# A change to a kernel

A Trainium2 kernel in raw Bass. Each change is traced through the code before it is run; then its result is given, and at the end why.

## The inputs

From the reference program:

~~~python
kernel_name = 'mk_adaln_ffn_d1_seqx_r4_6805c0'
~~~

The reference program's inputs, by name, type and shape:

~~~text
x: float32 [128, 64, 1024]
itok_B_78_3631: int32 [128]
L0_cond_log_dt: float32 [64]
L0_cond_C: float32 [64, 64, 2]
L0_cond_log_A_real: float32 [64, 64]
L0_cond_A_imag: float32 [64, 64]
L0_cond_D: float32 [64]
L0_ffn_router_weight: float32 [64, 1024]
L0_ffn_router_bias: float32 [64]
L0_ffn_expert_bias: float32 [64, 1024]
~~~

## The kernel

This version passes the check below. Parts that the changes do not touch are left out, as marked.

~~~python
from contextlib import ExitStack
import numpy as np
import concourse.bass as bass
from concourse import mybir
F32 = mybir.dt.float32
F32R = mybir.dt.float32r
# ... lines 7 to 12 stand in the diff
NC = L // P
HALF = NC // 2
G = H // 2
UNROLL = 4
HB = 2 * UNROLL
NI, NA = 64, L // 64
NJ = NI + 2 * NA
ROW = P + L
ROUND = 1.5 * 2.0 ** 23
# ... lines 22 to 27 left out
def inverse_two_pi_parts():
    x = 1.0 / (2.0 * np.pi)
    c1 = np.round(x * 2 ** 14) / 2 ** 14
    c2 = np.round((x - c1) * 2 ** 26) / 2 ** 26
    return float(c1), float(c2), float(x - c1 - c2)
def build(nc, x, x_rev, lens, modes, d_skip, router, router_bias, expert_bias, steps, offsets, l_index,
          identity, out):
    ctx = ExitStack()
    with ctx:
        def sb(name, shape, dt=F32):
            return ctx.enter_context(nc.sbuf_tensor(name, shape, dt))
        def ps(name, shape):
# ... lines 40 to 54 stand in the diff
        len_f = sb("len_f", [P, B])
        l_idx = sb("l_idx", [P, NC])
        rwt = sb("rwt", [P, NC, E])
        rbias = sb("rbias", [P, 1])
        ebt = sb("ebt", [P, L])
        ebt_hi = sb("ebt_hi", [P, L], F32R)
        ebt_lo = sb("ebt_lo", [P, L], F32R)
# ... lines 62 to 68 stand in the diff
        escore = sb("escore", [P, 2, E])
        esum = sb("esum", [P, 2])
        rsum = sb("rsum", [P, 2])
        dropped = sb("dropped", [P, 2, E])
        kept = sb("kept", [P, 2, E])
        weight2 = sb("weight2", [P, 2, 2, E])
        weight_t = sb("weight_t", [P, 2 * B], F32R)
        md = sb("md", [P, 5, H])
        dsk = sb("dsk", [1, H])
        st = sb("st", [P, NJ])
        off = sb("off", [P, NJ])
        cx = sb("cx", [P, 24, H])
        qx = sb("qx", [P, 6, H])
        cb_hi = sb("cb_hi", [P, H], F32R)
        ci = sb("ci", [P, 2, H], I32)
        turn_hi = sb("turn_hi", [P, H])
        turn_lo = sb("turn_lo", [P, H])
        decay = sb("decay", [P, H])
        coef_own = sb("coef_own", [P, H])
        coef_oth = sb("coef_oth", [P, H])
        ph = sb("ph", [P, HB, NJ])
        ph_int = sb("ph_int", [P, HB, NJ])
        ph_lo = sb("ph_lo", [P, HB, NJ])
        dec = sb("dec", [P, HB, NI + NA])
        sn = sb("sn", [P, HB, NJ])
        ex = sb("ex", [P, HB, NI + NA])
        w_own = sb("w_own", [P, HB, NA])
# ... lines 96 to 103 stand in the diff
        bias_p = ps("bias_p", [P, 2, 2, 2 * B])
        logit_p = bank_t[:, 0:256]
        weight_p = bank_t[:, 256:512]
# ... lines 107 to 117 stand in the diff
        steps_loaded = sem("steps_loaded")
        consts_loaded = sem("consts_loaded")
        zeros_made = sem("zeros_made")
        pad_written = sem("pad_written")
        filter_written = sem("filter_written")
        const_step = sem("const_step")
        const_hi = sem("const_hi")
        mask_ready = sem("mask_ready")
# ... lines 126 to 129 left out
        head_dve = sem("head_dve")
        head_act = sem("head_act")
        tab_pool = sem("tab_pool")
        tab_dve = sem("tab_dve")
# ... lines 134 to 142 stand in the diff
        z_half = sem("z_half")
# ... lines 144 to 150 stand in the diff
        drop_done = sem("drop_done")
        kept_step = sem("kept_step")
# ... lines 153 to 156 left out
        expert_hi_ready = sem("expert_hi_ready")
        expert_lo_ready = sem("expert_lo_ready")
# ... lines 159 to 161 left out
        mixed = sem("mixed")
        final = sem("final")
        last_final = sem("last_final")
        block = ctx.enter_context(nc.Block())
        def run(eng, group, last):
            for g in range(UNROLL):
                group(g, 0, g)
            with eng.Fori(1, G // UNROLL - 1, 1) as it:
                for k in range(UNROLL):
                    group(it * UNROLL + k, it, k)
            for g in range(G - UNROLL, last):
                group(g, g // UNROLL, g % UNROLL)
        def bias_in(g, half):
            if isinstance(g, int) and g >= G - 2 and half == 1:
                return y[g % 2][:, :, :].rearrange("p (t q j) b -> p t q (j b)", t=2, q=2)
            return bias_p[:, :, :, :]
        def there(g):
            return 0 <= g < G if isinstance(g, int) else True
# ... lines 180 to 188 stand in the diff
            sp.dma_start(rwt[:, :, :], router).then_inc(consts_loaded, 16)
            sp.dma_start(rbias[:, :], router_bias).then_inc(consts_loaded, 16)
            sp.dma_start(ebt[:, :], expert_bias).then_inc(consts_loaded, 16)
            sp.dma_start(ident[:, :], identity).then_inc(consts_loaded, 16)
            sp.dma_start(us[1][:, :, :, :], x_rev[1]).then_inc(u_loaded[1], 16)
# ... lines 194 to 242 stand in the diff
            nc.gpsimd.memset(ones[:, :].bitcast(F32), 1.0).then_inc(zeros_made, 1)
            def tables(nb, c0=0, c1=HB, done=tab_pool):
                n = c1 - c0
                hs = slice(c0, c1) if isinstance(nb, int) and nb == 0 else bass.ts(nb, HB)
                if not (isinstance(nb, int) and nb == 0):
                    pool.wait_ge(tab_dve, 10 * nb)
                def along_steps(a, width=NJ):
                    return a[:, hs].unsqueeze(2).broadcast_to([P, n, width])
                def for_channels(a, width=NJ):
                    return a[:, 0:width].unsqueeze(1).broadcast_to([P, n, width])
                nc.gpsimd.tensor_tensor(ph[:, c0:c1, :], along_steps(turn_hi), for_channels(st), ALU.mult)\
                  .then_inc(done, 1)
                nc.gpsimd.tensor_tensor(ph_lo[:, c0:c1, :], along_steps(turn_lo), for_channels(st), ALU.mult)\
                  .then_inc(done, 1)
                pool.wait_ge(done, 4 * nb + 1)
                nc.gpsimd.tensor_tensor(ph[:, c0:c1, :], ph[:, c0:c1, :], for_channels(off), ALU.add)\
# ... lines 259 to 274 stand in the diff
                nc.gpsimd.tensor_tensor(o, a, b, op).then_inc(quotient_step, 1)
            pool.wait_ge(modes_loaded, 16)
# ... lines 277 to 284 left out
            step(5, q[2], q[2], q[3], ALU.subtract)
            step(6, q[4], c_im, are, ALU.mult)
            step(7, q[5], c_re, aim, ALU.mult)
            step(8, q[4], q[4], q[5], ALU.add)
# ... lines 289 to 311 stand in the diff
                act.wait_ge(u_loaded[k % 2], 32 * it + 16 * (k // 2) + 16)
                if not (isinstance(g, int) and g < 2):
                    act.wait_ge(conv_half, 4 * g - 4)
# ... lines 315 to 336 stand in the diff
            act.wait_ge(const_hi, 3)
            nc.scalar.activation(cx[:, 10, :], cx[:, 9, :], ACT.Sin, scale=TWO_PI).then_inc(const_hi, 1)
            nc.scalar.activation(cx[:, 11, :], cx[:, 9, :], ACT.Sin, scale=TWO_PI / 2).then_inc(const_hi, 1)
            act.wait_ge(head_pool, 4)
            nc.scalar.activation(ex[:, 0:2, :], dec[:, 0:2, :], ACT.Exp).then_inc(head_act, 1)
# ... lines 342 to 381 stand in the diff
                        ins = nc.scalar.activation(escore[:, j, :], token[:, j, :], ACT.Exp,
                                                   bias=neg_max[:, j:j + 1], accum_out=esum[:, j:j + 1])
# ... lines 384 to 389 stand in the diff
            steps_done = [0]
            def link(ins, behind=0):
                steps_done[0] += 1
                ins.then_inc(const_step, 1)
# ... lines 394 to 396 left out
            def ts(o, a, s1, s2, op0, op1, behind=0):
                link(nc.vector.tensor_scalar(o, a, s1, s2, op0, op1), behind)
            def stt(o, a, s, b, op0, op1, behind=0):
                link(nc.vector.scalar_tensor_tensor(o, a, s, b, op0, op1), behind)
            steady = (tab_pool, tab_dve, tab_act)
            head = (head_pool, head_dve, head_act)
            def reduce_phases(nb, c0, c1, from_pool, done, from_act, steps):
                t, whole, low = (a[:, c0:c1, :] for a in (ph, ph_int, ph_lo))
                for n in steps:
                    if n == 0:
                        dve.wait_ge(from_pool, 4 * nb + 3)
                    else:
                        dve.wait_ge(done, 10 * nb + n)
                    if n in (0, 3):
                        ins = nc.vector.tensor_scalar(whole, t, ROUND, ROUND, ALU.add, ALU.subtract)
                    elif n in (1, 4):
                        ins = nc.vector.tensor_tensor(t, t, whole, ALU.subtract)
                    else:
                        ins = nc.vector.tensor_tensor(t, t, low, ALU.add)
                    ins.then_inc(done, 1)
            def make_tables(nb, c0, c1, from_pool, done, from_act):
                n = c1 - c0
                hs = slice(c0, c1) if isinstance(nb, int) and nb == 0 else bass.ts(nb, HB)
                dve.wait_ge(from_act, 2 * nb + 2)
                if not (isinstance(nb, int) and nb == 0):
                    dve.wait_ge(filter_mm, UNROLL * nb)
                nc.vector.tensor_tensor(tab_v[:, c0:c1, :], sn[:, c0:c1, 0:NI], ex[:, c0:c1, 0:NI], ALU.mult)\
                  .then_inc(done, 1)
                nc.vector.tensor_tensor(w_own[:, c0:c1, :], sn[:, c0:c1, NI:NI + NA],
                                        coef_own[:, hs].unsqueeze(2).broadcast_to([P, n, NA]), ALU.mult)\
                  .then_inc(done, 1)
                nc.vector.tensor_tensor(w_oth[:, c0:c1, :], sn[:, c0:c1, NI + NA:NJ],
                                        coef_oth[:, hs].unsqueeze(2).broadcast_to([P, n, NA]), ALU.mult)\
                  .then_inc(done, 1)
                dve.wait_ge(done, 10 * nb + 8)
                nc.vector.tensor_tensor(w_own[:, c0:c1, :], w_own[:, c0:c1, :], w_oth[:, c0:c1, :], ALU.add)\
                  .then_inc(done, 1)
                dve.wait_ge(done, 10 * nb + 9)
# ... lines 435 to 460 left out
            dve.sem_inc(exps_ready, 1)
            tt(c[0], aim, dt, ALU.mult)
            dve.sem_inc(const_hi, 1)
            stt(decay[:, :], are, -1.0, dt, ALU.mult, ALU.mult)
            c1, c2, c3 = inverse_two_pi_parts()
# ... lines 466 to 482 left out
            ts(c[5], bh, c2, None, ALU.mult, ALU.bypass)
            tt(c[3], c[3], c[5], ALU.add, behind=1)
            stt(q, q, EXP_SERIES[2], rest, ALU.add, ALU.mult, behind=1)
            ts(turn_hi[:, :], c[3], ROUND18, ROUND18, ALU.add, ALU.subtract, behind=1)
            stt(q, q, EXP_SERIES[3], rest, ALU.add, ALU.mult, behind=1)
            tt(c[2], c[2], turn_hi[:, :], ALU.subtract, behind=1)
# ... lines 489 to 497 left out
            dve.sem_inc(turns_ready, 1)
            tt(c[8], turn_hi[:, :], turn_lo[:, :], ALU.add, behind=1)
            stt(c[18], two_k, -1.0, c[18], ALU.add, ALU.add, behind=1)
            ts(c[7], c[8], ROUND, ROUND, ALU.add, ALU.subtract)
            tt(c[9], c[8], c[7], ALU.subtract)
            dve.sem_inc(const_hi, 1)
# ... lines 504 to 507 left out
            reduce_phases(0, 0, 2, *head, steps=(0,))
# ... lines 509 to 511 left out
            reduce_phases(0, 0, 2, *head, steps=(1,))
            tt(c[20], c[19], c[17], ALU.mult, behind=1)
            reduce_phases(0, 0, 2, *head, steps=(2,))
            tt(c[5], c[6], c[21], ALU.mult, behind=1)
            reduce_phases(0, 0, 2, *head, steps=(3,))
            tt(c[20], c[20], c[18], ALU.add, behind=1)
            reduce_phases(0, 0, 2, *head, steps=(4,))
# ... lines 519 to 521 left out
            tt(coef_own[0:N, :], cx[0:N, 3, :], cx[0:N, 5, :], ALU.add, behind=1)
            stt(coef_own[N:P, :], cx[N:P, 3, :], -1.0, cx[N:P, 5, :], ALU.mult, ALU.subtract, behind=1)
# ... lines 524 to 531 stand in the diff
                                        u_hi[k % 2][:, :, :, :].bitcast(F32), ALU.subtract)\
                  .then_inc(u_lo_ready, 1)
# ... lines 534 to 550 stand in the diff
                nc.vector.tensor_scalar(neg_max[:, :], top8[:, :, 0], -1.0, None, ALU.mult, ALU.bypass)\
                  .then_inc(max_step, 1)
                for j in range(2):
# ... lines 554 to 559 stand in the diff
                nc.vector.scalar_tensor_tensor(kept[:, :, :], dropped[:, :, :], LOWEST, escore[:, :, :],
                                               ALU.is_equal, ALU.mult).then_inc(kept_step, 1)
                dve.wait_ge(kept_step, 2 * g + 2)
                if not (isinstance(g, int) and g == 0):
                    dve.wait_ge(weight_mm, g)
                nc.vector.tensor_tensor(weight2[:, :, :, :], kept[:, :, :].unsqueeze(2).broadcast_to([P, 2, 2, E]),
                                        rsum[:, :].unsqueeze(2).unsqueeze(3).broadcast_to([P, 2, 2, E]), ALU.mult)\
                  .then_inc(weights_ready, 1)
            def low_weights(g):
                dve.wait_ge(weight_hi_ready, g + 1)
                nc.vector.tensor_tensor(weight_t[E:P, :], weight_p[E:P, :], weight_t[E:P, :].bitcast(F32),
                                        ALU.subtract).then_inc(weight_t_ready, 1)
            def scale(g, k, half):
                dve.wait_ge(wsum_mm, g + 1)
                zv = zs[k % 4][:, half * HALF:(half + 1) * HALF, :, :].rearrange("p c j b -> p c (j b)")
                nc.vector.tensor_tensor(zv, zv, wsum_p.unsqueeze(1).broadcast_to([P, HALF, 2 * B]), ALU.mult)\
                  .then_inc(scaled, 1)
            def mix(g, k, half):
                cs = slice(half * HALF, (half + 1) * HALF)
                dve.wait_ge(scaled, 2 * g + half + 1)
                dve.wait_ge(bias_mm, 2 * g + half + 1)
                zv = zs[k % 4][:, cs, :, :].rearrange("p (q t) j b -> p q t (j b)", t=2)
                nc.vector.tensor_tensor(zv, zv, bias_in(g, half).rearrange("p t q n -> p q t n"), ALU.add)\
# ... lines 583 to 657 stand in the diff
        def _(pe):
            def filters_of(g, it, k):
                if isinstance(g, int) and g == 0:
                    pe.wait_ge(head_dve, 10)
                else:
                    pe.wait_ge(tab_dve, 10 * (it + k // UNROLL) + 10)
                    pe.wait_ge(k_copied, g)
                if not (isinstance(g, int) and g < 4):
                    pe.wait_ge(scaled, 2 * g - 6)
                for j in range(2):
                    hb = 2 * (k % UNROLL) + j
                    ins = nc.tensor.matmul(filter_p[:, j * NI:(j + 1) * NI], tab_w[:, hb, :], tab_v[:, hb, :],
                                           start=True, stop=True)
# ... lines 671 to 696 stand in the diff
                        ins = nc.tensor.matmul(logit_p[odd * E:(odd + 1) * E, :], rwt[:, 2 * q + odd, :],
                                               zs[k % 4][:, 2 * q + odd, :, :], start=(q == 0),
                                               stop=(q == NC // 2 - 1))
                ins.then_inc(logits_mm, 1)
            def tokens(g):
                pe.wait_ge(logit_t_ready, g + 1)
                for j in range(2):
                    ins = nc.tensor.transpose(token_p[:, j * P:(j + 1) * P], logit_t[:, j * B:(j + 1) * B],
                                              ident[:, :])
                ins.then_inc(token_mm, 1)
            def weights(g):
                pe.wait_ge(weights_ready, g + 1)
                if not (isinstance(g, int) and g == 0):
                    pe.wait_ge(weight_t_ready, g)
                for j in range(2):
                    ins = nc.tensor.transpose(weight_p[:, j * B:(j + 1) * B],
                                              weight2[:, j, :, :].rearrange("p t e -> p (t e)"), ident[:, :])
                ins.then_inc(weight_mm, 1)
            def weight_sums(g):
                if not (isinstance(g, int) and g == 0):
                    pe.wait_ge(scaled, 2 * g)
                pe.wait_ge(k_copied, min(g + 4, G) if isinstance(g, int) else g + 4)
                pe.wait_ge(weight_t_ready, g + 1)
                nc.tensor.matmul(wsum_p, ones[:, :], weight_t[:, :], start=True, stop=True)\
                  .then_inc(wsum_mm, 1)
            def bias(g, half):
                if isinstance(g, int) and g == 0 and half == 0:
                    pe.wait_ge(expert_lo_ready, 1)
                if isinstance(g, int) and g >= G - 2 and half == 1:
                    pe.wait_ge(z_half, 4 * G)
                elif not (isinstance(g, int) and g == 0 and half == 0):
                    pe.wait_ge(mixed, 2 * g + half)
                for q in range(2):
                    for odd in range(2):
                        cols = bass.ts(4 * half + 2 * q + odd, P)
                        nc.tensor.matmul(bias_in(g, half)[:, odd, q, :], ebt_hi[:, cols], weight_t[:, :],
                                         start=True, stop=False)
                        ins = nc.tensor.matmul(bias_in(g, half)[:, odd, q, :], ebt_lo[:, cols], weight_t[:, :],
# ... lines 735 to 750 stand in the diff
                    tokens(g - 1)
                if there(g - 2):
                    bias(g - 2, 1)
                convolve(g, it, k, 1, 0)
                if there(g + 2):
                    filters_of(g + 2, it, k + 2)
                convolve(g, it, k, 1, 1)
# ... lines 758 to 767 stand in the diff
            bias(G - 1, 0)
            bias(G - 1, 1)
def kernel(x, itok_B_78_3631, L0_cond_log_dt, L0_cond_C, L0_cond_log_A_real, L0_cond_A_imag, L0_cond_D,
# ... lines 771 to 780 left out
    modes = np.stack([np.broadcast_to(log_dt, (P, H)), twice(log_a), twice(a_im), twice(c_in[:, :, 0]),
                      twice(c_in[:, :, 1])], axis=1)
    steps = np.concatenate([np.arange(NI), NI * np.arange(NA), NI * np.arange(NA)])
    cosine_first = np.repeat([0.25, 0.0], N)[:, None]
    offsets = np.concatenate([np.broadcast_to(cosine_first, (P, NI + NA)),
                              np.broadcast_to(0.25 - cosine_first, (P, NA))], axis=1)
    by_group = x.reshape(B, G, 2, NC, P).transpose(1, 4, 3, 2, 0)
    sent = {
        "x": by_group.reshape(G, P, 2 * L),
        "x_rev": by_group[:, ::-1].reshape(G, P, 2 * L),
        "lens": np.broadcast_to(length, (P, B)),
        "modes": modes,
        "d_skip": d.reshape(1, H),
        "router": rw.reshape(E, NC, P).transpose(2, 1, 0),
        "router_bias": np.concatenate([rb, np.zeros(E, rb.dtype)]).reshape(P, 1),
        "expert_bias": np.concatenate([eb, eb], axis=0),
        "steps": np.broadcast_to(steps, (P, NJ)).astype(f32),
        "offsets": offsets.astype(f32),
        "l_index": (np.arange(P)[:, None] + P * np.arange(NC)[None, :]).astype(f32),
# ... lines 800 to 803 left out
    aps = {name: nc.dram_tensor(f"in_{name}", a.shape, mybir.dt.from_np(a.dtype), kind="ExternalInput").ap()
           for name, a in sent.items()}
    out = nc.dram_tensor("out_dram", (G, P, 2 * L), F32, kind="ExternalOutput").ap()
# ... lines 807 to 809 left out
    return got.reshape(G, P, NC, 2, B).transpose(4, 0, 3, 2, 1).reshape(B, H, L)
~~~

## The check

Each version is built for the chip and then run in the instruction-level simulator with its race detector on. The run must end, and the outputs must be finite and agree with the reference within bounds. A version can fail by a data race, a semaphore race, a deadlock, NaN or inf, wrong values, a read of memory that it has not written, or a refusal by the build. The simulator fills memory that was never written with NaN and refuses most reads of bytes that still belong to an earlier tile.

## Change 1, to the kernel above

~~~diff
--- before.py
+++ after.py
@@ -7,6 +7,7 @@
 I32 = mybir.dt.int32
 ALU = mybir.AluOpType
 ACT = mybir.ActivationFunctionType
+AXIS = mybir.AxisListType
 P = 128
 B, H, L = 128, 64, 1024
 N, E, TOP = 64, 64, 8
@@ -40,15 +41,12 @@
             return ctx.enter_context(nc.psum_tensor(name, shape, F32))
         def sem(name):
             return ctx.enter_context(nc.semaphore(name))
-        filters = nc.dram_tensor("filters", [H, ROW], F32, kind="Internal").ap()
-        toeplitz = bass.AP(filters.tensor, filters.offset + 1, [[ROW, H], [1, P], [1, L]])
-        xs = [sb(f"xs{i}", [P, NC, 2, B]) for i in range(2)]
+        filters = nc.dram_tensor("filters", [H * 2, ROW], F32, kind="Internal").ap()
+        toeplitz = bass.AP(filters.tensor, filters.offset + 1, [[2 * ROW, H], [1, P], [ROW, 2], [1, L]])
         us = [sb(f"us{i}", [P, NC, 2, B]) for i in range(2)]
         u_hi = [sb(f"u_hi{i}", [P, NC, 2, B], F32R) for i in range(2)]
         u_lo = [sb(f"u_lo{i}", [P, NC, 2, B], F32R) for i in range(2)]
-        toe = [sb(f"toe{i}", [P, L]) for i in range(4)]
-        toe_hi = [sb(f"toe_hi{i}", [P, L], F32R) for i in range(2)]
-        toe_lo = [sb(f"toe_lo{i}", [P, L], F32R) for i in range(2)]
+        toe = [sb(f"toe{i}", [P, 2, L], F32R) for i in range(4)]
         zs = [sb(f"zs{i}", [P, NC, 2, B]) for i in range(4)]
         mask = sb("mask", [P, NC, B])
         len_i = sb("len_i", [P, B], I32)
@@ -62,7 +60,6 @@
         ident = sb("ident", [P, P])
         ones = sb("ones", [P, P], F32R)
         logit_t = sb("logit_t", [P, 2 * B])
-        halves = sb("halves", [P, 2, 2, E])
         token = sb("token", [P, 2, E])
         top8 = sb("top8", [P, 2, TOP])
         neg_max = sb("neg_max", [P, 2])
@@ -96,8 +93,9 @@
         w_oth = sb("w_oth", [P, HB, NA])
         tab_v = sb("tab_v", [P, HB, NI])
         tab_w = sb("tab_w", [P, HB, NA])
-        k_sb = sb("k_sb", [NA, 2, NI])
-        zeros = sb("zeros", [H, P])
+        k_full = sb("k_full", [NA, 2, NI])
+        k_parts = sb("k_parts", [NA, 2, 2, NI], F32R)
+        zeros = sb("zeros", [H * 2, P])
         y = [ps(f"y{i}", [P, NC, B]) for i in range(2)]
         bank_t = ps("bank_t", [P, 512])
         bank_s = ps("bank_s", [P, 512])
@@ -107,11 +105,10 @@
         token_p = bank_t[:, 0:256]
         wsum_p = bank_s[:, 0:256]
         filter_p = bank_s[0:NA, 256:384]
-        x_loaded = [sem(f"x_loaded{i}") for i in range(2)]
+        x_added = [sem(f"x_added{i}") for i in range(4)]
+        x_last_loaded = sem("x_last_loaded")
         u_loaded = [sem(f"u_loaded{i}") for i in range(2)]
         first_loaded = sem("first_loaded")
-        first_hi_ready = sem("first_hi_ready")
-        first_lo_ready = sem("first_lo_ready")
         toe_loaded = [sem(f"toe_loaded{i}") for i in range(4)]
         out_stored = [sem(f"out_stored{i}") for i in range(4)]
         modes_loaded = sem("modes_loaded")
@@ -134,9 +131,9 @@
         tab_act = sem("tab_act")
         filter_mm = sem("filter_mm")
         k_copied = sem("k_copied")
-        k_full = sem("k_full")
-        toe_hi_ready = sem("toe_hi_ready")
-        toe_lo_ready = sem("toe_lo_ready")
+        k_skipped = sem("k_skipped")
+        k_hi_ready = sem("k_hi_ready")
+        k_lo_ready = sem("k_lo_ready")
         u_hi_ready = sem("u_hi_ready")
         u_lo_ready = sem("u_lo_ready")
         conv_half = sem("conv_half")
@@ -144,7 +141,6 @@
         logits_mm = sem("logits_mm")
         logit_t_ready = sem("logit_t_ready")
         token_mm = sem("token_mm")
-        halves_ready = sem("halves_ready")
         token_ready = sem("token_ready")
         max_step = sem("max_step")
         exp_done = sem("exp_done")
@@ -180,9 +176,9 @@
         @block.sync
         def _(sp):
             sp.dma_start(md[:, :, :], modes).then_inc(modes_loaded, 16)
-            sp.dma_start(us[0][:, :, :, :], x_rev[0]).then_inc(u_loaded[0], 16)
             sp.dma_start(st[:, :], steps).then_inc(steps_loaded, 16)
             sp.dma_start(off[:, :], offsets).then_inc(steps_loaded, 16)
+            sp.dma_start(us[0][:, :, :, :], x_rev[0]).then_inc(u_loaded[0], 16)
             sp.dma_start(dsk[:, :], d_skip).then_inc(steps_loaded, 16)
             sp.dma_start(len_i[:, :], lens).then_inc(consts_loaded, 16)
             sp.dma_start(l_idx[:, :], l_index).then_inc(consts_loaded, 16)
@@ -194,49 +190,48 @@
             sp.wait_ge(zeros_made, 1)
             sp.dma_start(filters[:, 0:P], zeros[:, :]).then_inc(pad_written, 16)
             def write_filter(g):
-                sp.wait_ge(k_full, g + 1)
-                sp.dma_start(filters[bass.ts(g, 2), P:ROW].rearrange("s (a i) -> a s i", a=NA), k_sb[:, :, :])\
-                  .then_inc(filter_written, 16)
+                sp.wait_ge(k_lo_ready, g + 1)
+                sp.dma_start(filters[bass.ts(g, 4), P:ROW].rearrange("r (a i) -> a r i", a=NA),
+                             k_parts[:, :, :, :].bitcast(F32).rearrange("a s t i -> a (s t) i")).then_inc(filter_written, 16)
             def load_toeplitz(g, k):
                 for j in range(2):
                     slot = (2 * k + j) % 4
                     if not (isinstance(g, int) and g < 2):
-                        sp.wait_ge(toe_lo_ready, 2 * g + j - 3)
+                        sp.wait_ge(conv_half, 4 * g - 6 + 2 * j)
                     if j == 0:
                         sp.wait_ge(filter_written, 16 * g + 16)
-                    sp.dma_start(toe[slot][:, :], toeplitz[2 * g + j]).then_inc(toe_loaded[slot], 16)
+                    sp.dma_start(toe[slot][:, :, :].bitcast(F32), toeplitz[2 * g + j]).then_inc(toe_loaded[slot], 16)
             sp.wait_ge(pad_written, 16)
             write_filter(0)
             sp.wait_ge(filter_written, 16)
             for half in range(2):
                 cols = slice(half * L // 2, (half + 1) * L // 2)
-                sp.dma_start(toe[0][:, cols], toeplitz[0][:, cols])\
+                sp.dma_start(toe[0][:, :, cols].bitcast(F32), toeplitz[0][:, :, cols])\
                   .then_inc(toe_loaded[0] if half else first_loaded, 16)
-            sp.dma_start(toe[1][:, :], toeplitz[1]).then_inc(toe_loaded[1], 16)
-            write_filter(1)
+            sp.dma_start(toe[1][:, :, :].bitcast(F32), toeplitz[1]).then_inc(toe_loaded[1], 16)
             def group(g, it, k):
                 if there(g + 2):
                     sp.wait_ge(u_lo_ready, g + 1)
                     sp.dma_start(us[k % 2][:, :, :, :], x_rev[g + 2]).then_inc(u_loaded[k % 2], 16)
+                elif isinstance(g, int) and g == G - 2:
+                    sp.wait_ge(u_lo_ready, G - 1)
+                    sp.dma_start(us[0][:, :, :, :], x[G - 1]).then_inc(x_last_loaded, 16)
                 if there(g + 1):
+                    write_filter(g + 1)
                     load_toeplitz(g + 1, k + 1)
-                if there(g - 2):
-                    for half in range(2):
-                        if half == 1 and not there(g - 1):
-                            sp.wait_ge(last_final, 1)
-                        else:
-                            sp.wait_ge(final, 2 * g - 3 + half)
-                        cs = slice(half * HALF, (half + 1) * HALF)
-                        sp.dma_start(out[g - 2].rearrange("p (c n) -> p c n", c=NC)[:, cs, :],
-                                     zs[(k - 2) % 4][:, cs, :, :].rearrange("p c j b -> p c (j b)"))\
-                          .then_inc(out_stored[(k - 2) % 4], 16)
-                if there(g):
-                    sp.dma_start(xs[k % 2][:, :, :, :], x[g]).then_inc(x_loaded[k % 2], 16)
-                if there(g + 2):
-                    write_filter(g + 2)
+                if there(g - 3):
+                    sp.wait_ge(x_added[(k - 3) % 4], 16 * it + 16 * ((k - 3) // 4) + 16)
+                    sp.dma_start(out[g - 3], zs[(k - 3) % 4][:, :, :, :].rearrange("p c j b -> p (c j b)"))\
+                      .then_inc(out_stored[(k - 3) % 4], 16)
             run(sp, group, G + 2)
+            for half in range(2):
+                sp.wait_ge(last_final if half else final, 1)
+                cs = slice(half * HALF, (half + 1) * HALF)
+                sp.dma_start(out[G - 1].rearrange("p (c n) -> p c n", c=NC)[:, cs, :],
+                             zs[(G - 1) % 4][:, cs, :, :].rearrange("p c j b -> p c (j b)"))\
+                  .then_inc(out_stored[(G - 1) % 4], 16)
             for i in range(4):
-                sp.wait_ge(out_stored[i], 32 * (G // 4))
+                sp.wait_ge(out_stored[i], 16 * (G // 4) + (16 if i == (G - 1) % 4 else 0))
         @block.gpsimd
         def _(pool):
             nc.gpsimd.memset(zeros[:, :], 0.0).then_inc(zeros_made, 1)
@@ -259,16 +254,10 @@
                   .then_inc(done, 1)
                 nc.gpsimd.tensor_tensor(dec[:, c0:c1, :], along_steps(decay, NI + NA), for_channels(st, NI + NA),
                                         ALU.mult).then_inc(done, 1)
-            def residual(g, it, k, half):
-                cs = slice(half * HALF, (half + 1) * HALF)
-                pool.wait_ge(x_loaded[k % 2], 32 * it + 16 * (k // 2) + 16)
-                pool.wait_ge(mixed, 2 * g + half + 1)
-                nc.gpsimd.tensor_tensor(zs[k % 4][:, cs, :, :], zs[k % 4][:, cs, :, :], xs[k % 2][:, cs, :, :],
-                                        ALU.add).then_inc(final, 1)
-            def split_toeplitz(g, k, j):
-                pool.wait_ge(toe_hi_ready, 2 * g + j + 1)
-                nc.gpsimd.tensor_tensor(toe_lo[j][:, :], toe[(2 * k + j) % 4][:, :], toe_hi[j][:, :].bitcast(F32),
-                                        ALU.subtract).then_inc(toe_lo_ready, 1)
+            def add_x(g, k):
+                pool.wait_ge(mixed, 2 * g + 2)
+                nc.gpsimd.dma_start(zs[k % 4][:, :, :, :].rearrange("p c j b -> p (c j b)"), x[g], accum_op=ALU.add)\
+                  .then_inc(x_added[k % 4], 16)
             def step(n, o, a, b, op):
                 if n:
                     pool.wait_ge(quotient_step, n)
@@ -289,23 +278,19 @@
             pool.wait_ge(turns_ready, 1)
             pool.wait_ge(steps_loaded, 48)
             tables(0, 0, 2, head_pool)
+            pool.wait_ge(head_dve, 10)
             tables(0, 2, HB)
-            pool.wait_ge(u_hi_ready, 1)
-            nc.gpsimd.tensor_tensor(u_lo[0][:, :, :, :], us[0][:, :, :, :], u_hi[0][:, :, :, :].bitcast(F32),
-                                    ALU.subtract).then_inc(u_lo_ready, 1)
-            pool.wait_ge(toe_lo_ready, 1)
             def group(g, it, k):
-                if there(g):
-                    split_toeplitz(g, k, 1)
-                if there(g - 2):
-                    residual(g - 2, it, k - 2, 0)
-                if there(g + 1):
-                    split_toeplitz(g + 1, k + 1, 0)
-                if there(g - 2) and there(g - 1):
-                    residual(g - 2, it, k - 2, 1)
                 if k == 0 and there(g + UNROLL):
                     tables(it + 1)
-            run(pool, group, G + 2)
+                if there(g - 2):
+                    add_x(g - 2, k - 2)
+            run(pool, group, G + 1)
+            cs = slice(0, HALF)
+            pool.wait_ge(x_last_loaded, 16)
+            pool.wait_ge(mixed, 2 * G - 1)
+            nc.gpsimd.tensor_tensor(zs[(G - 1) % 4][:, cs, :, :], zs[(G - 1) % 4][:, cs, :, :], us[0][:, cs, :, :],
+                                    ALU.add).then_inc(final, 1)
         @block.scalar
         def _(act):
             def split(g, it, k):
@@ -315,22 +300,21 @@
                 nc.scalar.activation(u_hi[k % 2][:, :, :, :], us[k % 2][:, :, :, :], ACT.Copy)\
                   .then_inc(u_hi_ready, 1)
             def tables(nb, c0=0, c1=HB):
+                act.wait_ge(tab_pool, 4 * nb + 4)
+                nc.scalar.activation(ex[:, c0:c1, :], dec[:, c0:c1, :], ACT.Exp).then_inc(tab_act, 1)
                 act.wait_ge(tab_dve, 10 * nb + 5)
                 nc.scalar.activation(sn[:, c0:c1, :], ph[:, c0:c1, :], ACT.Sin, scale=TWO_PI).then_inc(tab_act, 1)
-                act.wait_ge(tab_pool, 4 * nb + 4)
-                nc.scalar.activation(ex[:, c0:c1, :], dec[:, c0:c1, :], ACT.Exp).then_inc(tab_act, 1)
             def take_filter(g):
+                act.wait_ge(filter_mm, g + 1)
+                if not (isinstance(g, int) and g == 0):
+                    act.wait_ge(k_lo_ready, g)
+                nc.scalar.activation(k_full[:, :, :].rearrange("a j i -> a (j i)"), filter_p, ACT.Copy)\
+                  .then_inc(k_copied, 1)
+            def round_filter(g):
+                act.wait_ge(k_skipped, g + 1)
                 if not (isinstance(g, int) and g == 0):
                     act.wait_ge(filter_written, 16 * g)
-                act.wait_ge(filter_mm, g + 1)
-                nc.scalar.activation(k_sb[:, :, :].rearrange("a j i -> a (j i)"), filter_p, ACT.Copy)\
-                  .then_inc(k_copied, 1)
-            def split_toeplitz(g, it, k, j):
-                slot = (2 * k + j) % 4
-                act.wait_ge(toe_loaded[slot], 32 * it + 16 * ((2 * k + j) // 4) + 16)
-                if not (isinstance(g, int) and g == 0):
-                    act.wait_ge(conv_half, 4 * g + 2 * j - 2)
-                nc.scalar.activation(toe_hi[j][:, :], toe[slot][:, :], ACT.Copy).then_inc(toe_hi_ready, 1)
+                nc.scalar.activation(k_parts[:, :, 0, :], k_full[:, :, :], ACT.Copy).then_inc(k_hi_ready, 1)
             act.wait_ge(const_hi, 1)
             nc.scalar.activation(cb_hi[:, :], cx[:, 0, :], ACT.Copy).then_inc(const_hi, 1)
             split(0, 0, 0)
@@ -342,40 +326,26 @@
             act.wait_ge(head_dve, 5)
             nc.scalar.activation(sn[:, 0:2, :], ph[:, 0:2, :], ACT.Sin, scale=TWO_PI).then_inc(head_act, 1)
             take_filter(0)
-            tables(0, 2)
+            round_filter(0)
             act.wait_ge(consts_loaded, 96)
             nc.scalar.activation(ebt_hi[:, :], ebt[:, :], ACT.Copy).then_inc(expert_hi_ready, 1)
-            for half in range(2):
-                cols = slice(half * L // 2, (half + 1) * L // 2)
-                act.wait_ge(toe_loaded[0] if half else first_loaded, 16)
-                nc.scalar.activation(toe_hi[0][:, cols], toe[0][:, cols], ACT.Copy).then_inc(first_hi_ready, 1)
-            act.wait_ge(first_hi_ready, 2)
-            act.sem_inc(toe_hi_ready, 1)
+            tables(0, 2)
             take_filter(1)
+            round_filter(1)
             def group(g, it, k):
                 if there(g - 2):
                     act.wait_ge(weight_mm, g - 1)
                     if not (isinstance(g, int) and g == 2):
                         act.wait_ge(bias_mm, 2 * (g - 2))
                     nc.scalar.activation(weight_t[:, :], weight_p, ACT.Copy).then_inc(weight_hi_ready, 1)
-                if there(g):
-                    split_toeplitz(g, it, k, 1)
+                if there(g + 1):
+                    split(g + 1, it, k + 1)
                 if there(g - 1):
                     act.wait_ge(logits_mm, g)
                     nc.scalar.activation(logit_t[:, :], logit_p, ACT.Identity, bias=rbias[:, 0:1])\
                       .then_inc(logit_t_ready, 1)
-                if there(g + 1):
-                    split(g + 1, it, k + 1)
                 if k == 2 and there(g + UNROLL - k):
                     tables(it + 1)
-                if there(g - 1):
-                    act.wait_ge(token_mm, g)
-                    if not (isinstance(g, int) and g == 1):
-                        act.wait_ge(token_ready, g - 1)
-                    nc.scalar.activation(halves[:, :, :, :].rearrange("p j t e -> p (j t e)"), token_p, ACT.Copy)\
-                      .then_inc(halves_ready, 1)
-                if there(g + 1):
-                    split_toeplitz(g + 1, it, k + 1, 0)
                 if there(g - 1):
                     act.wait_ge(max_step, 3 * g)
                     for j in range(2):
@@ -384,6 +354,7 @@
                     ins.then_inc(exp_done, 1)
                 if there(g + 2):
                     take_filter(g + 2)
+                    round_filter(g + 2)
             run(act, group, G + 2)
         @block.vector
         def _(dve):
@@ -524,8 +495,12 @@
             tt(coef_oth[:, :], c[8], c[7], ALU.subtract)
             def add_skip(g):
                 dve.wait_ge(k_copied, g + 1)
-                nc.vector.tensor_tensor(k_sb[0:1, :, 0], k_sb[0:1, :, 0], dsk[0:1, bass.ts(g, 2)], ALU.add)\
-                  .then_inc(k_full, 1)
+                nc.vector.tensor_tensor(k_full[0:1, :, 0], k_full[0:1, :, 0], dsk[0:1, bass.ts(g, 2)], ALU.add)\
+                  .then_inc(k_skipped, 1)
+            def split_filter(g):
+                dve.wait_ge(k_hi_ready, g + 1)
+                nc.vector.tensor_tensor(k_parts[:, :, 1, :], k_full[:, :, :], k_parts[:, :, 0, :].bitcast(F32),
+                                        ALU.subtract).then_inc(k_lo_ready, 1)
             def split(g, k):
                 dve.wait_ge(u_hi_ready, g + 1)
                 nc.vector.tensor_tensor(u_lo[k % 2][:, :, :, :], us[k % 2][:, :, :, :],
@@ -534,17 +509,19 @@
             def masked(g, it, k, j, half):
                 cs = slice(half * HALF, (half + 1) * HALF)
                 if j == 0 and half == 0 and not (isinstance(g, int) and g < 4):
-                    dve.wait_ge(out_stored[k], 32 * it)
+                    dve.wait_ge(out_stored[k], 16 * it)
                 dve.wait_ge(conv_half, 4 * g + 2 * j + half + 1)
                 nc.vector.tensor_tensor(zs[k][:, cs, j, :], y[j][:, cs, :], mask[:, cs, :], ALU.mult)\
                   .then_inc(z_half, 1)
             def add_logits(g):
-                dve.wait_ge(halves_ready, g + 1)
+                dve.wait_ge(token_mm, g + 1)
                 if not (isinstance(g, int) and g == 0):
                     dve.wait_ge(exp_done, g)
-                nc.vector.tensor_tensor(token[:, :, :], halves[:, :, 0, :], halves[:, :, 1, :], ALU.add)\
-                  .then_inc(token_ready, 1)
-            def softmax(g):
+                nc.vector.tensor_reduce(token[:, :, :], token_p.rearrange("p (j t e) -> p j e t", j=2, t=2), AXIS.X,
+                                        ALU.add).then_inc(token_ready, 1)
+            def top(g):
+                dve.wait_ge(mask_ready, 1 + NC)
+                dve.wait_ge(token_ready, g + 1)
                 for j in range(2):
                     nc.vector.max(top8[:, j, :], token[:, j, :]).then_inc(max_step, 1)
                 dve.wait_ge(max_step, 3 * g + 2)
@@ -554,6 +531,7 @@
                     ins = nc.vector.match_replace(out=dropped[:, j, :], in_to_replace=top8[:, j, :],
                                                   in_values=token[:, j, :], imm_value=LOWEST)
                 ins.then_inc(drop_done, 1)
+            def weigh(g):
                 dve.wait_ge(exp_done, g + 1)
                 nc.vector.reciprocal(rsum[:, :], esum[:, :]).then_inc(kept_step, 1)
                 dve.wait_ge(drop_done, g + 1)
@@ -583,75 +561,72 @@
                   .then_inc(mixed, 1)
             def last_residual():
                 cs = slice(HALF, NC)
-                dve.wait_ge(x_loaded[(G - 1) % 2], 16 * (G // 2))
+                dve.wait_ge(x_last_loaded, 16)
                 dve.wait_ge(mixed, 2 * G)
                 nc.vector.tensor_tensor(zs[(G - 1) % 4][:, cs, :, :], zs[(G - 1) % 4][:, cs, :, :],
-                                        xs[(G - 1) % 2][:, cs, :, :], ALU.add).then_inc(last_final, 1)
+                                        us[0][:, cs, :, :], ALU.add).then_inc(last_final, 1)
             make_tables(0, 0, 2, *head)
-            reduce_phases(0, 2, HB, *steady, steps=(0, 1))
             add_skip(0)
-            reduce_phases(0, 2, HB, *steady, steps=(2, 3, 4))
+            split_filter(0)
+            split(0, 0)
+            reduce_phases(0, 2, HB, *steady, steps=(0, 1, 2, 3, 4))
             dve.wait_ge(consts_loaded, 96)
             nc.vector.tensor_copy(len_f[:, :], len_i[:, :]).then_inc(mask_ready, 1)
             dve.wait_ge(mask_ready, 1)
             for cc in range(NC):
                 nc.vector.tensor_scalar(mask[:, cc, :], len_f[:, :], l_idx[:, cc:cc + 1], None, ALU.is_gt,
                                         ALU.bypass).then_inc(mask_ready, 1)
+            dve.wait_ge(mask_ready, 1 + NC)
             make_tables(0, 2, HB, *steady)
-            for half in range(2):
-                cols = slice(half * L // 2, (half + 1) * L // 2)
-                dve.wait_ge(first_hi_ready, half + 1)
-                nc.vector.tensor_tensor(toe_lo[0][:, cols], toe[0][:, cols], toe_hi[0][:, cols].bitcast(F32),
-                                        ALU.subtract).then_inc(first_lo_ready, 1)
-            dve.wait_ge(first_lo_ready, 2)
-            dve.sem_inc(toe_lo_ready, 1)
-            dve.wait_ge(mask_ready, 1 + NC)
-            dve.wait_ge(expert_hi_ready, 1)
-            nc.vector.tensor_tensor(ebt_lo[:, :], ebt[:, :], ebt_hi[:, :].bitcast(F32), ALU.subtract)\
-              .then_inc(expert_lo_ready, 1)
-            add_skip(1)
             def group(g, it, k):
                 tables_next = there(g + UNROLL - k)
                 if there(g - 2):
                     low_weights(g - 2)
+                if isinstance(g, int) and g == 0:
+                    add_skip(1)
                 masked(g, it, k, 0, 0)
+                if there(g + 1):
+                    split(g + 1, k + 1)
+                if there(g + 1):
+                    split_filter(g + 1)
+                if isinstance(g, int) and g == 0:
+                    dve.wait_ge(expert_hi_ready, 1)
+                    nc.vector.tensor_tensor(ebt_lo[:, :], ebt[:, :], ebt_hi[:, :].bitcast(F32), ALU.subtract)\
+                      .then_inc(expert_lo_ready, 1)
                 if there(g - 2):
                     scale(g - 2, k - 2, 0)
+                    mix(g - 2, k - 2, 0)
                     scale(g - 2, k - 2, 1)
-                    mix(g - 2, k - 2, 0)
-                if tables_next and k == 1:
-                    reduce_phases(it + 1, 0, HB, *steady, steps=(0, 1))
-                if there(g + 1):
-                    split(g + 1, k + 1)
-                masked(g, it, k, 0, 1)
                 if tables_next and k == 2:
                     make_tables(it + 1, 0, HB, *steady)
+                masked(g, it, k, 0, 1)
                 if there(g - 1):
                     add_logits(g - 1)
-                    dve.wait_ge(token_ready, g)
+                    top(g - 1)
                 if there(g - 2):
                     mix(g - 2, k - 2, 1)
                 if there(g - 1):
-                    softmax(g - 1)
-                if tables_next and k == 1:
-                    reduce_phases(it + 1, 0, HB, *steady, steps=(2, 3, 4))
+                    weigh(g - 1)
                 masked(g, it, k, 1, 0)
                 if there(g + 2):
                     add_skip(g + 2)
+                if tables_next and k == 0:
+                    reduce_phases(it + 1, 0, HB, *steady, steps=(0, 1))
+                if tables_next and k == 1:
+                    reduce_phases(it + 1, 0, HB, *steady, steps=(2, 3, 4))
                 masked(g, it, k, 1, 1)
             run(dve, group, G)
             low_weights(G - 2)
             scale(G - 2, UNROLL - 2, 0)
+            mix(G - 2, UNROLL - 2, 0)
+            add_logits(G - 1)
+            top(G - 1)
             scale(G - 2, UNROLL - 2, 1)
-            add_logits(G - 1)
-            dve.wait_ge(token_ready, G)
-            softmax(G - 1)
-            mix(G - 2, UNROLL - 2, 0)
+            weigh(G - 1)
+            mix(G - 2, UNROLL - 2, 1)
             low_weights(G - 1)
-            mix(G - 2, UNROLL - 2, 1)
             for half in range(2):
                 scale(G - 1, UNROLL - 1, half)
-            for half in range(2):
                 mix(G - 1, UNROLL - 1, half)
             last_residual()
         @block.tensor
@@ -671,26 +646,27 @@
                 ins.then_inc(filter_mm, 1)
             def convolve(g, it, k, j, half):
                 first = HALF * half
-                if isinstance(g, int) and g == 0 and j == 0:
-                    pe.wait_ge(first_lo_ready, half + 1)
-                elif half == 0:
-                    pe.wait_ge(toe_lo_ready, 2 * g + j + 1)
+                slot = (2 * k + j) % 4
+                if isinstance(g, int) and g == 0 and j == 0 and half == 0:
+                    pe.wait_ge(first_loaded, 16)
+                elif half == 0 or (isinstance(g, int) and g == 0):
+                    pe.wait_ge(toe_loaded[slot], 32 * it + 16 * (k // 2) + 16)
                 if half == 0 and j == 0:
                     pe.wait_ge(u_lo_ready, g + 1)
                 if not (isinstance(g, int) and g == 0):
                     pe.wait_ge(z_half, 4 * g + 2 * j + half - 3)
-                parts = ((toe_hi[j], u_hi[k % 2]), (toe_hi[j], u_lo[k % 2]), (toe_lo[j], u_hi[k % 2]))
+                parts = ((0, u_hi[k % 2]), (0, u_lo[k % 2]), (1, u_hi[k % 2]))
                 work = [(0, 0)] + [(d, p) for d in range(1, first + HALF) for p in range(3)] + [(0, 1), (0, 2)]
                 for n, (d, p) in enumerate(work):
-                    tile, u = parts[p]
+                    part, u = parts[p]
                     lo, hi = max(first, d), first + HALF
-                    ins = nc.tensor.matmul(y[j][:, lo:hi, :], tile[:, d * P:(d + 1) * P],
+                    ins = nc.tensor.matmul(y[j][:, lo:hi, :], toe[slot][:, part, d * P:(d + 1) * P],
                                            u[:, lo - d:hi - d, j, :], start=(n == 0), stop=(n == len(work) - 1))
                 ins.then_inc(conv_half, 1)
             def logits(g, k):
                 pe.wait_ge(z_half, 4 * g + 4)
                 if not (isinstance(g, int) and g == 0):
-                    pe.wait_ge(halves_ready, g)
+                    pe.wait_ge(token_ready, g)
                     pe.wait_ge(weight_t_ready, g)
                 for q in range(NC // 2):
                     for odd in range(2):
@@ -735,16 +711,16 @@
                                                start=False, stop=True)
                 ins.then_inc(bias_mm, 1)
             filters_of(0, 0, 0)
-            filters_of(1, 0, 1)
             pe.wait_ge(consts_loaded, 96)
             pe.wait_ge(zeros_made, 2)
             def group(g, it, k):
                 convolve(g, it, k, 0, 0)
-                if there(g - 2):
-                    weight_sums(g - 2)
+                if isinstance(g, int) and g == 0:
+                    filters_of(1, 0, 1)
                 if there(g - 1):
                     logits(g - 1, k - 1)
                 if there(g - 2):
+                    weight_sums(g - 2)
                     bias(g - 2, 0)
                 convolve(g, it, k, 0, 1)
                 if there(g - 1):
@@ -758,10 +734,10 @@
                 if there(g - 1):
                     weights(g - 1)
             run(pe, group, G)
+            logits(G - 1, UNROLL - 1)
             weight_sums(G - 2)
-            logits(G - 1, UNROLL - 1)
+            bias(G - 2, 0)
             tokens(G - 1)
-            bias(G - 2, 0)
             bias(G - 2, 1)
             weights(G - 1)
             weight_sums(G - 1)
~~~

### Trace

1. Hunks in order.
 - `AXIS` is added.
 - `filters` becomes [128, ROW], and `toeplitz` gains a part dimension.
 - `xs`, `toe_hi`, `toe_lo`, `halves` and `k_sb` go. `toe` becomes [P, 2, L] F32R ×4. `k_full` and `k_parts` are new, and `zeros` has 128 rows.
 - Semaphores: `x_added[4]`, `x_last_loaded`, `k_skipped`, `k_hi_ready` and `k_lo_ready` come in. The old toe, first and halves ones go.
 - SP: `us[0]` loads later. Filter write, Toeplitz load and store (g-3) are reordered, and the last group is stored in halves.
 - Pool: an accumulating DMA `add_x` replaces the residual, and the splits leave.
 - ACT: Exp precedes Sin, `round_filter` is new, and the Toeplitz split and `halves` copy leave.
 - DVE: `split_filter`, `tensor_reduce` from PSUM, `top`/`weigh`, a new order and a new tail.
 - PE: it reads `toe[slot]` directly, `filters_of(1)` moves into group 0, and the tail is reordered.

2. Space. `toe` grows 16 KiB per partition. `xs` frees 16 KiB and `toe_hi`/`toe_lo` free 16 KiB. The total shrinks.

3. Does the DRAM layout agree? The write puts (s t) in rows 4g+2s+t. `toeplitz[2g+s]` starts at row 2(2g+s)+t, which is the same. The largest offset in a row is 1+127+1023 = 1151 = ROW-1, in bounds. Columns 0:128 of all 128 rows come from `zeros`, behind `pad_written`. write_filter(g+1) touches rows 4g+4 up, while in-flight loads of g read rows through 4g+3: disjoint.

4. Dtypes. The Trainium skill says a cast needs the GpSimd queue. Both SP transfers view the F32R tiles with `.bitcast(F32)`, so neither casts. The bytes in both parts were written as F32R by ACT and DVE, and the PE reads F32R on both sides. The hi/lo split of the filter before Toeplitz replication gives the same elements as the split after it.

5. Filter chain for g. take_filter waits `filter_mm` g+1 and `k_lo_ready` g, so split_filter(g-1) has read `k_full`. add_skip waits `k_copied` g+1. round_filter waits `k_skipped` g+1 and `filter_written` 16g, so DMA g-1 has read `k_parts`. split_filter waits `k_hi_ready` g+1, and the SP write waits `k_lo_ready` g+1. Every RAW and WAR is covered. Only one filter write is in flight, since load_toeplitz waits 16g+16 before the next.

6. Does start-up deadlock? filters_of(0) → take_filter(0) → add_skip(0) → round_filter(0) → split_filter(0) → SP write → toe loads. ACT then runs tables(0,2), needing `tab_pool` 4 and `tab_dve` 5. Pool waits `head_dve` 10 first, which the head make_tables gives. ACT's take_filter(1) needs `filter_mm` 2, issued after convolve(0,0,0). That needs `first_loaded` and `u_lo_ready` 1, which DVE split(0,0) gives before the loop. DVE's add_skip(1) sits before masked(0,0,0), yet convolve(0,0,0) and filters_of(1) wait for no `z_half`. `tab_dve` 10 comes before the DVE loop. It advances.

7. Toeplitz slots. Loading g, j waits `conv_half` 4g-6+2j, the last count of group g-2, channel j, which is the slot's last user. PE waits 32*it+16*(k//2)+16: g=0 gives 16, g=2 gives 32 on slot 0, g=31 (it 7, k 3) gives 256, its 16th load. Group 0's first half reads only columns below 512, behind `first_loaded`. Its second half waits `toe_loaded[0]` 16.

8. u buffers. ACT split(g+1) waits `conv_half` 4g before overwriting `u_hi`. DVE writes `u_lo` after `u_hi_ready` g+2, so it inherits that wait. The SP reload waits `u_lo_ready`. At g=30 `us[0]` is reloaded with `x[31]` after `u_lo_ready` 31, when ACT and DVE have read x_rev[30]; group 31 uses `us[1]`.

9. Do Exp first and its missing `tab_dve` wait race on `ex`? Pool's tables(nb) starts after `tab_dve` 10nb, when the old `ex` reads are over, and ACT waits `tab_pool` 4nb+4. That orders it. For nb=0 the column ranges 0:2 and 2:HB are disjoint. Sin still waits 10nb+5.

10. Steady cycle for tables. Pool makes them at k=0. DVE steps 0,1 run at k=0 and 2,3,4 at k=1, ACT runs at k=2 after logit_t, and make_tables(it+1) at k=2. The ACT wait is met by the prior DVE group. `filter_mm` 4nb was met in PE group k=1. filters_of(4it+4) at k=2 waits `tab_dve` 10(it+1)+10, issued before masked(g,0,1), ahead of what PE needs there. No cycle.

11. PSUM bank_t now has a DVE reader of `token_p`. Can it meet ACT or PE? ACT's read of weight_p(g-2) ends before low_weights(g-2), which precedes add_logits(g-1) on DVE. ACT's logit read ends before tokens(g-1). PE weights(g-1) waits `weights_ready` g, after the reduction, and logits(g) waits `token_ready` g. ACT's next weight read needs `weight_mm` g. All accesses are serial. The input view `p j e t` reduces over t only, giving [P,2,E], the old sum; one PSUM input on VectorE is legal and all is fp32.

12. bank_s. weight_sums(g-2) in PE group g waits `k_copied` g+2, the last filter issued. filters_of(g+2) waits `scaled` 2g-2, both scale halves of g-2. No collision.

13. PE/DVE order in group g. DVE mix(g-2,0) needs bias(g-2,0), which follows logits(g-1) and weight_sums. Those need `z_half` 4g, `token_ready` g-1 and `weight_t_ready` g-1, and low_weights(g-2) opens the DVE group. bias(g-2,1) waits `mixed` 2(g-2)+1, before masked(g,0,1). DVE's split_filter(g+1) needs round_filter(g+1), at the end of ACT group g-1, whose `filter_written` 16(g+1) needs SP group g-1 and split_filter(g). All precede.

14. `top` waits `token_ready`. ACT exp waits `max_step` 3g, and add_logits waits `exp_done`, protecting `token` and `neg_max`. `weigh` waits `exp_done` and `drop_done`.

15. add_x. The skill says accumulation is GpSimd-issued, and nothing else may touch the bytes. It waits `mixed` 2g+2, both halves. PE's logit reads precede `wsum_mm`. The SP store waits `x_added`: g=4it, k=0 stores 4it-3 on slot 1 at 16*it, the right count; k=3 gives 16it+16. masked(g+4) waits `out_stored[k]` 16*it. Each slot has one add in flight, so no shared-semaphore race. Shapes are [P, 2L] on both sides, as `sent["x"]` shows. Pool's G+1 trips reach g=30, and SP's G+2 trips store through 30.

16. Tail. PE: logits(31), weight_sums(30), bias(30,0), tokens(31), bias(30,1), weights(31), weight_sums(31), bias(31,·). DVE: low(30), scale0, mix0, add_logits(31), top, scale1, weigh, mix1, low(31), then scale and mix per half. mix(30,0) needs `bias_mm` 61, before tokens. mix(30,1) needs 62, after tokens, and add_logits has already passed. ACT's last weight_t waits `weight_mm` 32 and `bias_mm` 62. bias(31,0) waits `mixed` 62. All are met. Pool adds half 0 at `mixed` 63, DVE half 1 at 64, both behind `x_last_loaded`. Slot 3 ends at 7·16+32 = 144 = 128+16; the others at 128.

17. No fault was found in the printed lines. The riskiest access is the accumulating DMA on `zs`, closed by `pool.wait_ge(mixed, 2 * g + 2)` before it and the `x_added` wait after. What remains is builder acceptance of the new calls. The forecast is that it will pass.

Verdict before the run: it passes the check (chance of passing: 88 in 100).

### Result

The version passed the check. It also gave the right result on a Trainium2 chip.

## Why change 1 passed

A near version failed with a semaphore race:

~~~text
SemaphoreRace: Pool (I-525) increments semaphore 100:x_added0 from 240 to 256 and is not ordered after SP (I-378)'s wait for it >= 240, which can be met by Pool (I-521) (incremented it to 240) and also by this update: on hardware the wait may pass after either.
~~~

From that version to this one:

~~~diff
--- before.py
+++ after.py
@@ -106,5 +106,5 @@
         wsum_p = bank_s[:, 0:256]
         filter_p = bank_s[0:NA, 256:384]
-        x_added = [sem(f"x_added{i}") for i in range(2)]
+        x_added = [sem(f"x_added{i}") for i in range(4)]
         x_last_loaded = sem("x_last_loaded")
         u_loaded = [sem(f"u_loaded{i}") for i in range(2)]
@@ -195,9 +195,10 @@
                              k_parts[:, :, :, :].bitcast(F32).rearrange("a s t i -> a (s t) i")).then_inc(filter_written, 16)
             def load_toeplitz(g, k):
-                sp.wait_ge(filter_written, 16 * g + 16)
                 for j in range(2):
                     slot = (2 * k + j) % 4
                     if not (isinstance(g, int) and g < 2):
                         sp.wait_ge(conv_half, 4 * g - 6 + 2 * j)
+                    if j == 0:
+                        sp.wait_ge(filter_written, 16 * g + 16)
                     sp.dma_start(toe[slot][:, :, :].bitcast(F32), toeplitz[2 * g + j]).then_inc(toe_loaded[slot], 16)
             sp.wait_ge(pad_written, 16)
@@ -220,5 +221,5 @@
                     load_toeplitz(g + 1, k + 1)
                 if there(g - 3):
-                    sp.wait_ge(x_added[(k - 3) % 2], 32 * it + 16 * ((k - 3) // 2) + 16)
+                    sp.wait_ge(x_added[(k - 3) % 4], 16 * it + 16 * ((k - 3) // 4) + 16)
                     sp.dma_start(out[g - 3], zs[(k - 3) % 4][:, :, :, :].rearrange("p c j b -> p (c j b)"))\
                       .then_inc(out_stored[(k - 3) % 4], 16)
@@ -257,5 +258,5 @@
                 pool.wait_ge(mixed, 2 * g + 2)
                 nc.gpsimd.dma_start(zs[k % 4][:, :, :, :].rearrange("p c j b -> p (c j b)"), x[g], accum_op=ALU.add)\
-                  .then_inc(x_added[k % 2], 16)
+                  .then_inc(x_added[k % 4], 16)
             def step(n, o, a, b, op):
                 if n:
@@ -520,4 +521,5 @@
                                         ALU.add).then_inc(token_ready, 1)
             def top(g):
+                dve.wait_ge(mask_ready, 1 + NC)
                 dve.wait_ge(token_ready, g + 1)
                 for j in range(2):
~~~

The weakest place is the completion count of the accumulating DMAs. The message's pair is a Pool increment of `x_added0` from 240 to 256 and SP's wait for >= 240. With two semaphores, 240 is the count for group 28 and 256 the count for group 30.

In the loop such pairs were ordered. `add_x(g + 2)` needs `mixed` from DVE group g+4, which comes after `dve.wait_ge(out_stored[k], 16 * it)` in `masked`, and so after SP's wait and store for group g. Group 32 does not exist, so nothing held `add_x(30)` behind SP's wait for group 28 or behind the completion of `add_x(28)`.

Now `x_added` has four semaphores, indexed `k % 4`. Groups 28 and 30 use different ones. Groups 26 and 30 share one, but `masked(30)` first waits for `out_stored[2]` to reach 112, which includes the store of group 26, and SP issued that store after its `x_added` wait.

The rule comes from the message. The Trainium skill's page on DMA bandwidth and descriptors agrees: two DMAs in flight on one semaphore can fill each other's count, so a wait can pass before the earlier one has landed. The other differing lines, in `load_toeplitz` and `top`, do not touch this semaphore.

The trace in hindsight. The forecast was right. Step 15 decided it: it counted each `x_added` slot (16*it at k=0, 16it+16 at k=3) and paired it with the `out_stored[k]` wait in `masked`. Step 16 covered the tail, where the near version broke, but did not revisit this semaphore. The result settles the doubt in step 17 over builder acceptance of the new calls, such as `accum_op=ALU.add` and the PSUM `tensor_reduce`. No deciding step rested on a left-out line.

To carry over. When DMAs of successive groups share completion semaphores, check that each reuse is ordered after the earlier wait or after the increments that it counted, and check the last groups separately: a wait in a later group that orders the loop may not exist there.
